# A change to a kernel

A Trainium2 kernel in raw Bass. Each change is traced through the code before it is run; then its result is given, and at the end why.

## The inputs

The reference program's inputs, by name, type and shape:

~~~text
x: float32 [100000, 128]
src: int32 [50000]
dst: int32 [50000]
edge_attr_16: float32 [50000, 16]
edge_weight: float32 [50000]
L0_gnn_Ws: float32 [3, 128, 128]
L0_gnn_bs: float32 [3, 128]
L0_gnn_gammas: float32 [3, 128]
L0_gnn_betas: float32 [3, 128]
L1_gnn_wpool1: float32 [128, 128]
L1_gnn_bpool1: float32 [128]
L1_gnn_wself1: float32 [128, 128]
L1_gnn_weve1: float32 [128, 128]
L1_gnn_wconv1: float32 [2]
L1_gnn_bconv1: float32 [1]
L1_gnn_bias1: float32 [128]
L1_gnn_wpool2: float32 [128, 128]
L1_gnn_bpool2: float32 [128]
L1_gnn_wself2: float32 [128, 128]
L1_gnn_weve2: float32 [128, 128]
L1_gnn_wconv2: float32 [2]
L1_gnn_bconv2: float32 [1]
L1_gnn_bias2: float32 [128]
L2_gnn_W1_l: float32 [128, 128]
L2_gnn_W1_r: float32 [128, 128]
L2_gnn_b1: float32 [128]
L2_gnn_W2_l: float32 [128, 128]
L2_gnn_W2_r: float32 [128, 128]
L2_gnn_b2: float32 [128]
L3_gnn_Wl: float32 [128, 128]
L3_gnn_bl: float32 [128]
L3_gnn_Wr: float32 [128, 128]
L3_gnn_br: float32 [128]
L3_gnn_We: float32 [16, 128]
L3_gnn_att: float32 [4, 32]
L3_gnn_bias: float32 [128]
L3_gnn_gamma: float32 [128]
L3_gnn_beta: float32 [128]
~~~

## The kernel

This version passes the check below. Parts that the changes do not touch are left out, as marked.

~~~python
from contextlib import ExitStack
import concourse.bass as bass
from concourse import mybir
F32 = mybir.dt.float32
I32 = mybir.dt.int32
U8 = mybir.dt.uint8
ALU = mybir.AluOpType
ACT = mybir.ActivationFunctionType
AX = mybir.AxisListType
P = 128
D = 128
T = 8
H = 4
CH = P * T
HALF = CH // 2
BN_EPS = 1e-5
LN_EPS = 1e-5
BIG = 3.0e38
FAR = 1 << 20
# ... lines 20 to 25 stand in the diff
        self.node_chunks = -(-n_nodes // CH)
        self.edge_chunks = -(-n_edges // CH)
        self.edge_tiles = self.edge_chunks * T
        self.edges_padded = self.edge_chunks * CH
        self.node_pairs, self.edge_pairs = self.node_chunks // 2, self.edge_chunks // 2
        assert self.node_chunks % 2 == 0 and self.edge_chunks % 2 == 1 and self.edge_pairs > 2
# ... lines 32 to 34 left out
    def rows(self, c):
        return self.last_rows if isinstance(c, int) and c == self.node_chunks - 1 else P
def used_before(c, lag):
    return not isinstance(c, int) or c >= lag
def sweep(eng, chunks, full, step, peeled=1):
# ... lines 40 to 46 left out
def node_rows(t, c, sh):
    if isinstance(c, int) and c == sh.node_chunks - 1:
        part = t[0:sh.last_nodes, :]
    elif isinstance(c, int):
        part = t[sh.n - CH * (c + 1):sh.n - CH * c, :]
    else:
        part = t[bass.ds((sh.n - CH) - c * CH, CH), :]
    return part.rearrange("(p j) f -> p j f", j=T)
class Phase:
    def __init__(self, nc, name):
        self.nc, self.name, self.stack, self.sems = nc, name, ExitStack(), []
# ... lines 58 to 64 left out
    def sb(self, name, shape, dt=F32):
        return self.stack.enter_context(self.nc.sbuf_tensor(f"{self.name}_{name}", shape, dt))
    def ps(self, name, shape):
        return self.stack.enter_context(self.nc.psum_tensor(f"{self.name}_{name}", shape, F32))
    def sem(self, name):
        s = self.nc.alloc_semaphore(f"{self.name}_{name}")
        self.sems.append(s)
        return s
# ... lines 73 to 93 left out
def load_constants(nc, a, k):
# ... lines 95 to 107 left out
    rows = {"gcn_b0": a["L0_gnn_bs"][0], "gcn_b1": a["L0_gnn_bs"][1], "gcn_b2": a["L0_gnn_bs"][2],
            "eve_b1": a["L1_gnn_bias1"], "eve_b2": a["L1_gnn_bias2"], "eve_r1": a["L1_gnn_bias1"], "eve_r2": a["L1_gnn_bias2"],
            "sage_b1": a["L2_gnn_b1"], "sage_b2": a["L2_gnn_b2"],
            "gat_b": a["L3_gnn_bias"], "blb_row": a["L3_gnn_bl"], "gat_gamma": a["L3_gnn_gamma"], "gat_beta": a["L3_gnn_beta"]}
    heads, width = a["L3_gnn_att"].shape
    with Phase(nc, "const") as ph:
# ... lines 114 to 117 left out
        psum = [ph.ps(f"turn{i}", [P, 512]) for i in range(2)]
        eve_ps = ph.ps("eve", [P, 512])
        loaded = ph.sem("loaded")
        cleared = ph.sem("cleared")
        ident_made = ph.sem("ident_made")
        turned_ps = ph.sem("turned_ps")
        turned_sb = ph.sem("turned_sb")
# ... lines 125 to 130 stand in the diff
        loads += [(k[n][:, 0:1], w.rearrange("(f o) -> f o", o=1)) for n, w in columns.items()]
        loads += [(k[n][:, :], w.partition_broadcast(P)) for n, w in rows.items()]
        for i in (1, 2):
            loads += [(k[f"wconv{i}"][:, :], a[f"L1_gnn_wconv{i}"].partition_broadcast(P)),
                      (k[f"bconv{i}"][:, :], a[f"L1_gnn_bconv{i}"].partition_broadcast(P))]
        with nc.Block() as block:
            @block.sync
            def _(sp):
                sp.wait_ge(cleared, 7)
                for out, src in loads:
                    sp.dma_start(out, src).then_inc(loaded, 16)
            @block.gpsimd
            def _(pool):
                pool.memset(k["ident"][:, :], 0.0).then_inc(cleared, 1)
# ... lines 145 to 151 left out
                pool.affine_select(out=k["ident"][:, :], in_=k["ident"][:, :], compare_op=ALU.not_equal,
                                   fill=1.0, base=0, pattern=[[-1, P]], channel_multiplier=1).then_inc(ident_made, 1)
                pool.affine_select(out=k["flip"][:, :], in_=k["flip"][:, :], compare_op=ALU.not_equal,
                                   fill=1.0, base=1 - P, pattern=[[1, P]], channel_multiplier=1).then_inc(ident_made, 1)
                pool.wait_ge(ident_made, 2)
            @block.tensor
            def _(pe):
                pe.wait_ge(loaded, 16 * len(loads))
                pe.wait_ge(ident_made, 1)
                for i, n in enumerate(turned):
                    if i >= 2:
                        pe.wait_ge(turned_sb, i - 1)
                    pe.transpose(psum[i % 2][:, 0:D], raw[n][:, :], k["ident"][:, :]).then_inc(turned_ps, 1)
                pe.wait_ge(relu_done, 2)
                pe.wait_ge(turned_sb, len(turned))
                for i in (1, 2):
                    pe.matmul(eve_ps[:, (i - 1) * D:i * D], relu_bm[:, i - 1, :], k[f"eve{i}"][:, :],
# ... lines 169 to 174 stand in the diff
                for i in (1, 2):
                    dve.tensor_scalar(relu_b[:, i - 1:i], k[f"bconv{i}"][:, :], 0.0, None, ALU.max).then_inc(misc, 1)
# ... lines 177 to 196 left out
def edge_rows_load(eng, out, src, sh, lag, sem):
# ... lines 198 to 200 left out
    part = P - first
# ... lines 202 to 206 left out
    rest = sh.edge_tiles - groups * P
# ... lines 208 to 210 left out
def index_tables(nc, a, k, dram, sh):
# ... lines 212 to 214 left out
    with Phase(nc, "index") as ph:
        ints = {n: ph.sb(f"int_{n}", [P, groups, P], I32) for n in ("src", "dst", "prev")}
        flts = {n: ph.sb(f"flt_{n}", [P, groups, P]) for n in ("src", "dst", "prev", "ew", "same", "place", "near")}
# ... lines 218 to 230 left out
        loaded = ph.sem("loaded")
# ... lines 232 to 244 left out
        with nc.Block() as block:
# ... lines 246 to 284 left out
            def _(dve):
# ... lines 286 to 296 left out
                for i, n in enumerate(order):
# ... lines 298 to 306 left out
                    if i < 3:
                        dve.wait_ge(rows_turned, i + 1)
                        rows, bank = (dst_rows, ew_rows, mask_rows)[i], rows_ps[i % 2]
# ... lines 310 to 321 left out
            def _(pe):
                def turn_rows(i):
# ... lines 324 to 327 left out
                    for g, r in enumerate(rows_of):
                        mm = pe.transpose(rows_ps[i % 2][0:r, g, :], tab[:, g * P:g * P + r], k["ident"][:, :])
# ... lines 330 to 352 left out
        self.scale = ph.sb(f"{name}_scale", [P, T])
# ... lines 354 to 400 left out
        self.ph, self.k, self.sums_dram, self.sh, self.table, self.out = ph, k, dram["sums_gat"], sh, table, out
        self.sums, self.x, self.z1, self.z2, self.o = (
            [ph.sb(f"{n}{b}", [P, T, D]) for b in range(2)] for n in ("sums", "x", "z1", "z2", "o"))
# ... lines 404 to 415 left out
        ph, sh = self.ph, self.sh
# ... lines 417 to 436 left out
    def norm1(self, act, m, b, between=None):
# ... lines 438 to 551 left out
    def __init__(self, ph, name, slots, newton=False, copies=1):
# ... lines 553 to 556 left out
        self.scale = [ph.sb(f"{name}_scale{i}", [P, slots]) for i in range(copies)]
        self.shift = [ph.sb(f"{name}_shift{i}", [P, slots]) for i in range(copies)]
        self.step = ph.sem(f"{name}_step")
# ... lines 560 to 571 left out
        base, t, scale, eps = turn * self.steps, self.tmp, self.scale[copy], LN_EPS
# ... lines 573 to 590 left out
        base, t, scale = turn * self.steps, self.tmp, self.scale[copy]
# ... lines 592 to 609 left out
        self.sh, self.streams, self.out_dram = sh, streams, out
    def __enter__(self):
        super().__enter__()
        self.buf = {n: [self.sb(f"in_{n}{b}", [P, T, D]) for b in range(2)] for n in self.streams}
# ... lines 614 to 618 left out
        def step(c, b, q):
            n = self.sh.rows(c)
            for name, src in self.streams.items():
                if used_before(c, 2):
                    for sem, per in free[name]:
                        sp.wait_ge(sem, per * (c - 1))
                        sp.sem_inc(self.gate, 1)
                sp.dma_start(self.buf[name][b][0:n, :, :], node_rows(src, c, self.sh)).then_inc(self.landed[name][b], 16)
# ... lines 627 to 629 left out
    def have(self, eng, name, b, q):
        eng.wait_ge(self.landed[name][b], 16 * q + 16)
# ... lines 632 to 639 left out
        scaled, z_done = ph.sem("scaled"), ph.sem("z_done")
# ... lines 641 to 715 left out
def merged_sweep(eng, k, sh, edge_unit, node_unit, first_behind=2):
# ... lines 717 to 749 left out
def wait_from(eng, sem, n):
    if not isinstance(n, int) or n > 0:
        eng.wait_ge(sem, n)
class Conv(Phase):
    def __init__(self, nc, name, k, dram, sh, table, sums, out, streams, turn_banks, out_banks, fill=None, wide=D):
# ... lines 755 to 757 left out
        self.k, self.dram, self.sh, self.table, self.out_dram, self.streams = k, dram, sh, table, out, streams
        self.node_sums, self.turn_banks, self.out_banks = sums, turn_banks, out_banks
    def __enter__(self):
        super().__enter__()
        self.rows = [self.sb(f"rows{b}", [P, T, self.wide]) for b in range(4)]
# ... lines 763 to 769 left out
        self.e_turn = [self.ps(f"e_turn{i}", [P, HALF]) for i in range(self.turn_banks)]
        self.e_out = [self.ps(f"e_out{i}", [P, HALF]) for i in range(self.out_banks)]
        self.e_turned, self.e_turn_read = self.sem("e_turned"), self.sem("e_turn_read")
        self.e_multiplied, self.e_out_read = self.sem("e_multiplied"), self.sem("e_out_read")
        self.n_bank = [self.ps(f"n_bank{i}", [P, HALF]) for i in range(4)]
        self.n_turned, self.n_turn_read = self.sem("n_turned"), self.sem("n_turn_read")
        self.n_multiplied, self.n_out_read = self.sem("n_multiplied"), self.sem("n_out_read")
        self.buf = {n: [self.sb(f"in_{n}{b}", [P, T, D]) for b in range(2)] for n in self.streams}
        self.landed = {n: self.pair(f"landed_{n}") for n in self.streams}
        self.used = {n: self.sem(f"used_{n}") for n in self.streams if n != "y"}
        self.nodeT = self.sb("nodeT", [P, 4, HALF])
        self.nodes_turned = self.sem("nodes_turned")
        self.finished = self.sem("finished")
# ... lines 783 to 786 left out
        for sem, n in semaphores:
# ... lines 788 to 791 left out
        sh, k = self.sh, self.k
# ... lines 793 to 816 left out
        def step(q, s):
            c = 8 * q + s
            if not isinstance(c, int) or c + 2 < sh.edge_chunks:
                if used_before(c, 6):
                    pool.wait_ge(self.scattered[(s + 2) % 4], (2 * q + ((s - 6) // 4 + 1)) * (16 * T))
                    pool.sem_inc(self.gate, 1)
                copy_indices(c + 2, (s + 2) % 8)
            gather(c, s)
            if s % 2:
                for back in (5, 4):
                    if used_before(c, back):
                        scatter(c - back, (s - back) % 8)
# ... lines 829 to 842 left out
    def turn_half(self, pe, j, par, q, i, free):
        b, g = 2 * par + i // 2, 4 * j + i
        if i % 2 == 0:
            pe.wait_ge(self.gathered[b], 16 * T * q + 16 * T)
        wait_from(pe, free, g - self.turn_banks + 1)
        bank = self.e_turn[i % self.turn_banks]
        for n in range(H):
            mm = pe.transpose(bank[:, n * P:(n + 1) * P], self.rows[b][:, H * (i % 2) + n, 0:D], self.k["ident"][:, :])
        mm.then_inc(self.e_turned, 1)
    def multiply_half(self, pe, j, i, lhs, weight):
        g = 4 * j + i
        wait_from(pe, self.e_out_read, g - self.out_banks + 1)
        bank = self.e_out[i % self.out_banks]
        for n in range(H):
            mm = pe.matmul(bank[:, n * D:(n + 1) * D], lhs[:, n * P:(n + 1) * P], weight[:, :], start=True, stop=True)
# ... lines 858 to 891 left out
    def have(self, eng, name, m, b):
        eng.wait_ge(self.landed[name][b], 16 * m + 16)
    def turn_nodes(self, pe, m):
        for i in range(4):
            n = self.sh.rows(m * 2 + i // 2)
            if i % 2 == 0:
                self.have(pe, "y", m, i // 2)
            pe.wait_ge(self.n_out_read, 4 * m + i + 1)
            for t in range(H):
# ... lines 901 to 915 stand in the diff
            n = self.sh.rows(m * 2 + i // 2)
            act.wait_ge(self.n_turned, 4 * m + i + 1)
# ... lines 918 to 921 left out
            src = self.n_bank[i][:, :].rearrange("p (t n) -> p t n", n=P)[:, :, 0:n]
            if scale_shift is None:
                act.activation(out, src, ACT.Copy).then_inc(self.n_turn_read, 1)
            else:
                act.activation(out, src, ACT.Identity, bias=scale_shift[:, 1:2], scale=scale_shift[:, 0:1]).then_inc(self.n_turn_read, 1)
    def node_out(self, i, n=P):
        return self.n_bank[i][0:n, :].rearrange("p (t f) -> p t f", f=D)
    def multiplied_node(self, eng, m, i):
        eng.wait_ge(self.n_multiplied, 4 * m + i + 5)
    def read_node(self, eng, m, i):
        eng.wait_ge(self.n_out_read, 4 * m + i + 5)
    def store_before(self, act, m, out):
        act.wait_ge(self.finished, 2 * m + 2)
# ... lines 935 to 954 left out
def scan_start(eng, done, states, g, i):
    if isinstance(g, int) and g == 0:
        return 0.0
    eng.wait_ge(done, g)
    return states[:, (i - 1) % states.shape[1], HALF - 1:HALF]
class GcnEdges:
# ... lines 961 to 972 stand in the diff
            self.groups = -(-sh.edge_tiles // P)
            self.tail = sh.edge_tiles - (self.groups - 1) * P
# ... lines 975 to 978 left out
    def sync(self, sp, j, par, q, halves, back):
        for b in range(halves // 2):
            if not isinstance(j, int) or j >= 1:
                sp.wait_ge(self.weighted, 4 * j + 2 * b - 2)
                sp.sem_inc(self.ph.gate, 1)
            sp.dma_start(self.w_all[b][:, :], self.weights[bass.ds(j * (2 * CH) + b * CH, CH)].partition_broadcast(P)).then_inc(self.w_in[b], 16)
# ... lines 985 to 996 stand in the diff
                r = self.tail if g == self.groups - 1 else P
                mm = pe.transpose(bank[0:r, g * P:(g + 1) * P], self.w_tab[:, g * P:g * P + r], self.ph.k["ident"][:, :])
            mm.then_inc(self.w_turned, 1)
    def take_src_dinv(self, act, j, par, q, halves):
        for b in range(halves // 2):
            act.wait_ge(self.ph.gathered[2 * par + b], 16 * T * q + 16 * T)
            act.activation(self.src_dinv[:, bass.ds(j * (2 * T) + b * T, T)], self.ph.rows[2 * par + b][:, :, D], ACT.Copy).then_inc(self.ph.src_taken, 1)
    def sync_end(self, sp):
        if self.scale_shift is not None:
# ... lines 1006 to 1012 left out
    def make_weights(self, dve):
        dve.wait_ge(self.ph.src_taken, self.ph.sh.edge_chunks)
        dve.tensor_tensor(self.w_tab[:, :], self.src_dinv[:, :], self.ph.k["ew_tab"][:, :], ALU.mult).then_inc(self.w_made, 1)
    def weights_to_rows(self, dve):
        dve.wait_ge(self.w_turned, 1)
        found = self.ph.e_turn[0][:, :].rearrange("p (g e) -> p g e", e=P)
        dve.tensor_copy(self.w_rows[:, 0:self.groups - 1, :], found[:, 0:self.groups - 1, :])
        dve.tensor_copy(self.w_rows[0:self.tail, self.groups - 1, :], found[0:self.tail, self.groups - 1, :]).then_inc(self.w_in_rows, 1)
    def scalar(self, act, j, par, q, halves, back):
        ph, ss = self.ph, self.scale_shift
        if ss is None:
            self.take_src_dinv(act, j, par, q, halves)
# ... lines 1025 to 1047 stand in the diff
        if making:
            self.make_weights(dve)
        if back:
            wait_from(dve, ph.e_out_read, 4 * j - 4)
            dve.tensor_copy(self.scales[:, 0:back * H], ph.k["dinv_slot"][:, bass.ds((j - 1) * (2 * T), back * H)]).then_inc(self.scales_set, 1)
        for i in range(4):
# ... lines 1054 to 1056 left out
            if i < back:
                dve.wait_ge(ph.e_multiplied, g - 3)
                dve.wait_ge(self.scales_set, j)
                result_of_tiles(dve, ph, par, q, i, self.scales, self.bias)
            if i < halves:
# ... lines 1062 to 1068 stand in the diff
    par, q = before(par, q)
    ph.result_free(dve, par, q, i)
    for t in range(H):
        ins = dve.scalar_tensor_tensor(out=ph.result_half(par, i)[:, t, :], in0=ph.edge_out(i)[:, t, :],
                                       scalar=scales[:, i * H + t:i * H + t + 1], in1=bias[:, :], op0=ALU.mult, op1=ALU.add)
    ins.then_inc(ph.e_out_read, 1)
class EveEdges:
    def __init__(self, ph, no):
# ... lines 1077 to 1089 stand in the diff
        pass
    def tensor(self, pe, j, par, q, halves, back):
        ph = self.ph
# ... lines 1093 to 1130 stand in the diff
            wait_from(act, self.pooled_ps, g - 1)
            act.activation(self.xT[:, i % 2, :], ph.e_turn[i % ph.turn_banks][:, :], ACT.Copy).then_inc(ph.e_turn_read, 1)
        def begin(i):
            g = 4 * j + i
            wait_from(act, self.lo_done, g - 1)
            act.sem_inc(ph.gate, 1)
            act.activation(self.begin[:, i % 2, :], ph.k["same_run"][:, bass.ds(j * (4 * HALF) + i * HALF, HALF)], ACT.Copy,
                           bias=BIG, scale=-BIG).then_inc(self.begun, 1)
# ... lines 1139 to 1153 stand in the diff
            dve.wait_ge(ph.e_multiplied, 4 * jj + i + 1)
            ph.result_free(dve, p, n, i)
            dve.tensor_tensor(ph.result_half(p, i), ph.edge_out(i), spread_slots(self.bias[:, :], [P, H, D]), ALU.add).then_inc(ph.e_out_read, 1)
        def result_before(i):
            if i:
                result(j, par, q, i - 1)
            elif back:
                result(j - 1, *before(par, q), back - 1)
        def scans(i):
            g = 4 * j + i
# ... lines 1164 to 1189 stand in the diff
class SageEdges:
    def __init__(self, ph, weight, bias):
        self.ph, self.weight, self.bias = ph, weight, bias
        self.sums = ph.sb("sums", [P, 4, HALF])
        self.scales = ph.sb("e_scales", [P, 2 * T])
        self.summed, self.scales_set = ph.sem("summed"), ph.sem("e_scales_set")
# ... lines 1196 to 1199 left out
    def tensor(self, pe, j, par, q, halves, back):
        for i in range(4):
            if i < halves:
                self.ph.turn_half(pe, j, par, q, i, self.summed)
            if i < back:
                pe.wait_ge(self.summed, 4 * j + i - 3)
# ... lines 1206 to 1209 left out
        ph = self.ph
# ... lines 1211 to 1222 left out
                dve.tensor_tensor_scan(self.sums[:, i, :], ph.k["same_run"][:, bass.ds(j * (4 * HALF) + i * HALF, HALF)],
                                       ph.e_turn[i % ph.turn_banks][:, :], start, ALU.mult, ALU.add).then_inc(self.summed, 1)
class GcnNodes:
    def __init__(self, ph, no, scale_shift, next_scale_shift, as_rows):
        self.ph, self.no, self.scale_shift, self.next_ss, self.as_rows = ph, no, scale_shift, next_scale_shift, as_rows
        k = ph.k
        self.last = no == 2
        self.weight = k[f"gcn{no}"]
        self.res = "x0" if "x0" in ph.streams else "y"
        if self.res == "y":
            ph.used["y"] = ph.sem("used_y")
        self.res_b = [ph.sb(f"res_b{b}", [P, T, D]) for b in range(2)]
# ... lines 1235 to 1249 left out
        ph = self.ph
        ph.turn_nodes(pe, m)
        ph.multiply_nodes(pe, m, self.weight, lambda: self.add_gram(pe, m, (P, P)))
    def add_gram(self, pe, m, rows):
        for b in range(2):
            pe.wait_ge(self.ph.finished, 2 * m + b + 1)
            for t in range(T):
                mm = pe.matmul(self.gram[:, 0:D + 1], self.y1[b][0:rows[b], t, 0:D], self.y1[b][0:rows[b], t, :], start=False,
# ... lines 1258 to 1268 left out
        ph = self.ph
        ph.turned_to_sbuf(act, m, self.scale_shift)
        self.finish_scalar(act, m)
    def finish_scalar(self, act, m):
        ph = self.ph
        for b in range(2):
# ... lines 1275 to 1278 left out
            act.activation(self.y1[b][0:n, :, 0:D], self.acc[b][0:n, :, :], ACT.Copy if self.last else ACT.Relu).then_inc(ph.finished, 1)
# ... lines 1280 to 1282 left out
    def vector(self, dve, m, scattered):
        ph, k = self.ph, self.ph.k
        dve.wait_ge(ph.n_out_read, 4 * m + 4)
        for b in range(2):
            n = ph.sh.rows(m * 2 + b)
            column = bass.ds((ph.sh.node_chunks - 1) - m * 2 - b, 1)
# ... lines 1289 to 1296 stand in the diff
            ph.multiplied_node(dve, m, i)
            if i % 2 == 0:
                dve.wait_ge(ph.used[self.res], 2 * m + b + 3)
                dve.sem_inc(ph.used["sums"], 1)
                dve.wait_ge(self.scales_set, 2 * m + b + 1)
                dve.wait_ge(ph.finished, 2 * m + b + 1)
            for t in range(H):
                tt = H * (i % 2) + t
                ins = dve.scalar_tensor_tensor(out=self.acc[b][0:n, tt, :], in0=ph.node_out(i, n)[:, t, :],
                                               scalar=self.scales[b][0:n, tt:tt + 1], in1=self.res_b[b][0:n, tt, :],
                                               op0=ALU.mult, op1=ALU.add)
            ins.then_inc(ph.n_out_read, 1)
# ... lines 1309 to 1315 left out
    def vector_end(self, dve):
        ph, k, sh = self.ph, self.ph.k, self.ph.sh
        gamma, beta = k[f"gamma{self.no}"], k[f"beta{self.no}"]
        mean, sq, var, m2, root = (self.small[:, i:i + 1] for i in range(5))
        ss, step, gram = self.next_ss, self.bn_step, self.gram
        dve.wait_ge(self.gram_done, sh.node_chunks + 3)
        dve.tensor_tensor(self.diag[:, :], gram[:, 0:D], k["ident"][:, :], ALU.mult).then_inc(step, 1)
# ... lines 1323 to 1332 left out
        dve.tensor_tensor(ss[:, 0:1], root, gamma[:, :], ALU.mult).then_inc(step, 1)
        dve.wait_ge(step, 7)
        dve.tensor_tensor(m2, mean, ss[:, 0:1], ALU.mult).then_inc(step, 1)
        dve.wait_ge(step, 8)
        dve.tensor_tensor(ss[:, 1:2], beta[:, :], m2, ALU.subtract).then_inc(step, 1)
        dve.wait_ge(step, 9)
        if self.last:
            for i in range(2):
                dve.tensor_scalar(self.as_rows[2][:, i, :], k["ones"][:, :], ss[:, i:i + 1], None, ALU.mult).then_inc(step, 1)
# ... lines 1342 to 1344 left out
            for i in range(2):
                dve.tensor_copy(self.as_rows[i][:, :], ph.n_bank[0][:, i * D:(i + 1) * D]).then_inc(step, 1)
            dve.wait_ge(step, 14)
class LinearNodes:
# ... lines 1349 to 1357 stand in the diff
    def tensor_start(self, pe):
# ... lines 1359 to 1365 stand in the diff
        for b in range(2):
            dve.memset(self.z[b][:, :, :], 0.0).then_inc(self.z_done, 1)
        if self.finish == "norm":
            dve.wait_ge(self.z_done, 2)
            dve.memset(self.ln.stats[:, :, :], 1.0).then_inc(self.ln.step, 1)
            self.ln.solve_var(dve, 0)
    def vector(self, dve, m, scattered):
# ... lines 1373 to 1406 stand in the diff
            dve.wait_ge(self.ln.ready, m + 1)
            self.ln.solve_var(dve, m + 1)
# ... lines 1409 to 1419 stand in the diff
        self.ph.turned_to_sbuf(act, m)
        self.finish_scalar(act, m)
    def finish_scalar(self, act, m):
        ph = self.ph
        if self.finish == "norm":
            self.ln.take_root(act, m, ph.k["ln_eps"])
            act.wait_ge(self.ln.ready, m + 1)
        for b in range(2):
            n = ph.sh.rows((m - 1) * 2 + b)
            ph.out_free(act, m, b)
# ... lines 1430 to 1438 stand in the diff
    with nc.Block() as block:
        @block.gpsimd
# ... lines 1441 to 1464 left out
def gcn_conv(nc, k, dram, sh, name, no, table, x0, out, scale_shift, next_scale_shift, as_rows=None, fill=None):
    sums = dram["sums_gcn%d" % no]
# ... lines 1467 to 1470 left out
    with Conv(nc, name, k, dram, sh, gathered, sums, out, streams, turn_banks=2, out_banks=1, fill=fill, wide=wide) as ph:
        run_conv(nc, ph, GcnEdges(ph, k[f"gcn{no}"], k[f"gcn_b{no}"], scale_shift),
                 GcnNodes(ph, no, scale_shift, next_scale_shift, as_rows))
def eve_conv(nc, k, dram, sh, name, no, table, out, finish, x0=None, fill=None):
    sums = dram["sums_eve%d" % no]
    streams = {"y": table, "sums": sums} | ({"x0": x0} if x0 is not None else {})
    with Conv(nc, name, k, dram, sh, table, sums, out, streams, turn_banks=1, out_banks=1, fill=fill) as ph:
        run_conv(nc, ph, EveEdges(ph, no), LinearNodes(ph, k[f"self{no}"], finish))
def sage_conv(nc, k, dram, sh, name, no, table, out, finish, x0=None, fill=None):
    sums = dram["sums_sage%d" % no]
    streams = {"y": table, "sums": sums} | ({"x0": x0} if x0 is not None else {})
    with Conv(nc, name, k, dram, sh, table, sums, out, streams, turn_banks=2, out_banks=2, fill=fill) as ph:
        run_conv(nc, ph, SageEdges(ph, k[f"sage_l{no}"], k[f"sage_b{no}"]), LinearNodes(ph, k[f"sage_r{no}"], finish))
class Degrees(Phase):
    def __init__(self, nc, k, dram, sh, x, out, fill):
        super().__init__(nc, "deg")
        self.k, self.dram, self.sh, self.x_dram, self.out_dram = k, dram, sh, x, out
# ... lines 1488 to 1492 left out
        self.sums = [self.sb(f"sums{b}", [2, CH]) for b in range(2)]
# ... lines 1494 to 1505 left out
        self.summed, self.turned = self.sem("summed"), self.sem("turned")
# ... lines 1507 to 1522 left out
        sh, k = self.sh, self.k
# ... lines 1524 to 1526 left out
        def step(q, s):
            c, b = 8 * q + s, s % 4
            if not isinstance(c, int) or c + 2 < sh.edge_chunks:
                if used_before(c, 6):
                    pool.wait_ge(self.scattered[(s + 2) % 4], (2 * q + ((s - 6) // 4 + 1)) * (16 * T))
                    pool.sem_inc(self.gate, 1)
                copy_places(c + 2, (s + 2) % 8)
            pool.wait_ge(self.place_set, c + 1)
            pool.sem_inc(self.gate, 1)
            pool.wait_ge(self.deg_ready, c + 1)
            pool.sem_inc(self.gate, 1)
            for t in range(T):
                pool.indirect_dma_start(self.dram["degree"][:, :], bass.IndirectOffsetOnAxis(self.place_slot[s][:, t:t + 1], 0),
                                        self.deg_slot[b][:, t:t + 1], None, bounds_check=nodes_end,
                                        oob_is_err=False).then_inc(self.scattered[b], 16)
# ... lines 1542 to 1564 left out
        sh = self.sh
# ... lines 1566 to 1581 left out
    def tensor(self, pe, j, par, q, halves, back):
        for i in range(halves // 2):
# ... lines 1584 to 1589 left out
            for t in range(T):
                mm = pe.transpose(self.sums_bank[i][:, t, :], self.sums[i][:, t * P:(t + 1) * P], self.k["ident"][0:2, 0:2])
# ... lines 1592 to 1602 left out
        dve.tensor_tensor_scan(self.sums[i][:, :], self.k["same_run"][0:2, bass.ds(c * CH, CH)],
                               self.pairs[par][:, i * CH:(i + 1) * CH], start, ALU.mult, ALU.add).then_inc(self.summed, 1)
# ... lines 1605 to 1639 left out
        sh = self.sh
# ... lines 1641 to 1662 left out
        sh, k = self.sh, self.k
# ... lines 1664 to 1712 left out
class GatConv(Phase):
    def __init__(self, nc, name, a, k, dram, sh, table):
        super().__init__(nc, name)
        self.k, self.sh, self.table, self.attr_dram = k, sh, table, a["edge_attr_16"]
# ... lines 1717 to 1732 left out
        self.begin, self.fall, self.prob, self.num, self.den = (
            [self.sb(f"{n}{i}", [P, HALF]) for i in range(2)] for n in ("begin", "fall", "prob", "num", "den"))
# ... lines 1735 to 1784 left out
        def step(q, s):
            c = 8 * q + s
            if not isinstance(c, int) or c + 2 < sh.edge_chunks:
                if used_before(c, 6):
                    pool.wait_ge(self.scattered[(s + 2) % 4], (2 * q + ((s - 6) // 4 + 1)) * (16 * T))
                    pool.sem_inc(self.gate, 1)
                copy_indices(c + 2, (s + 2) % 8)
            gather(c, s)
            if used_before(c, 4):
                scatter(c - 4, (s + 4) % 8)
# ... lines 1795 to 1904 left out
    def scalar(self, act, j, par, q, halves, back):
# ... lines 1906 to 1926 left out
        def begin(i):
# ... lines 1928 to 1932 left out
            act.activation(self.begin[i % 2][:, :], k["same_run"][:, bass.ds((j - 1) * (2 * CH) + i * HALF, HALF)], ACT.Copy,
                           bias=-BIG, scale=BIG).then_inc(self.begun, 1)
# ... lines 1935 to 2055 left out
def build(nc, a, out):
# ... lines 2057 to 2070 left out
    with ExitStack() as ctx:
        k = {}
        early = ctx.enter_context(ExitStack())
        def keep(name, shape, dt=F32, stack=ctx):
            k[name] = stack.enter_context(nc.sbuf_tensor(f"k_{name}", shape, dt))
# ... lines 2076 to 2079 left out
        for n in ("gamma0", "gamma1", "gamma2", "beta0", "beta1", "beta2", "bpool1", "bpool2", "bl", "br", "blr", "att",
                  "bconv1", "bconv2", "ln_eps"):
            keep(n, [P, 1])
        for n in ("wconv1", "wconv2", "bn1", "bn2", "bn3"):
            keep(n, [P, 2])
        keep("first_dst", [1, 1], I32)
        keep("ready", [1, sh.edge_pairs + 1], I32)
        keep("edge_idx", [P, sh.edge_chunks + 1, 2, T], I32)
        keep("dst_idx", [P, sh.edge_tiles + T], I32)
        keep("same_run", [P, sh.edges_padded], U8)
        for n in ("pool1", "self1", "eve1", "pool2", "self2", "eve2", "sage_l1", "sage_r1", "sage_l2", "sage_r2", "gcn0", "gcn1", "gcn2",
                  "gcn_b0", "gcn_b1", "gcn_b2", "eve_b1", "eve_b2", "eve_r1", "eve_r2", "eve_c1", "eve_c2", "sage_b1", "sage_b2",
# ... lines 2092 to 2097 stand in the diff
        keep("dinv_sq", [P, sh.node_chunks, T], stack=early)
        load_constants(nc, a, k)
        index_tables(nc, a, k, dram, sh)
# ... lines 2101 to 2130 left out
~~~

## The check

Each version is built for the chip and then run in the instruction-level simulator with its race detector on. The run must end, and the outputs must be finite and agree with the reference within bounds. A version can fail by a data race, a semaphore race, a deadlock, NaN or inf, wrong values, a read of memory that it has not written, or a refusal by the build. The simulator fills memory that was never written with NaN and refuses most reads of bytes that still belong to an earlier tile.

## Change 1, to the kernel above

~~~diff
--- before.py
+++ after.py
@@ -20,6 +20,7 @@
 LOW = 2
 PACE = 2
 WIDE = D + 4
+PIECE = 2
 class Shapes:
     def __init__(self, n_nodes, n_edges):
         self.n, self.e = n_nodes, n_edges
@@ -125,6 +126,7 @@
         relu_done = ph.sem("relu_done")
         eve_const = ph.sem("eve_const")
         misc = ph.sem("misc")
+        mix_made = ph.sem("mix_made")
         loads = [(raw[n][:, :], w) for n, w in turned.items()]
         loads += [(k[n][0:w.shape[0], :], w) for n, w in plain.items()]
         loads += [(k["gat_e"][t * n_attr:(t + 1) * n_attr, t, :], a["L3_gnn_We"]) for t in range(T)]
@@ -169,6 +171,12 @@
                               start=True, stop=True).then_inc(eve_const, 1)
             @block.vector
             def _(dve):
+                dve.wait_ge(loaded, 16 * len(loads))
+                dve.wait_ge(ident_made, 1)
+                for i in (1, 2):
+                    for m in range(2):
+                        dve.tensor_scalar(k[f"mix{i}"][:, m, :], k["ident"][:, :], k[f"wconv{i}"][:, m:m + 1], None, ALU.mult).then_inc(mix_made, 1)
+                dve.wait_ge(mix_made, 4)
                 for i, n in enumerate(turned):
                     dve.wait_ge(turned_ps, i + 1)
                     dve.tensor_copy(k[n][:, :], psum[i % 2][:, 0:D]).then_inc(turned_sb, 1)
@@ -901,15 +909,22 @@
                 mm = pe.transpose(self.n_bank[i][:, t * P:t * P + n], self.buf["y"][i // 2][0:n, H * (i % 2) + t, :],
                                   self.k["ident"][0:n, 0:n])
             mm.then_inc(self.n_turned, 1)
-    def multiply_nodes(self, pe, m, weight, between=None):
+    def multiply_nodes(self, pe, m, weight, between=None, add=None):
         for i in range(4):
             if i == 2 and between:
                 between()
             n = self.sh.rows(m * 2 + i // 2)
             pe.wait_ge(self.n_turn_read, 4 * m + i + 1)
+            if add:
+                if i % 2 == 0:
+                    self.have(pe, add, m, i // 2)
+                half = self.buf[add][i // 2][0:n, H * (i % 2):H * (i % 2) + H, :]
+                mm = pe.matmul(self.n_bank[i][0:n, :], self.k["ident"][0:n, 0:n], half.rearrange("p t f -> p (t f)"), start=True, stop=False)
+                if i % 2:
+                    mm.then_inc(self.used[add], 1)
             for t in range(H):
                 mm = pe.matmul(self.n_bank[i][0:n, t * D:(t + 1) * D], self.nodeT[:, i, t * P:t * P + n], weight[:, :],
-                               start=True, stop=True)
+                               start=not add, stop=not add or t == H - 1)
             mm.then_inc(self.n_multiplied, 1)
     def turned_to_sbuf(self, act, m, scale_shift=None):
         for i in range(4):
@@ -961,12 +976,10 @@
     def __init__(self, ph, weight, bias, scale_shift):
         self.ph, self.weight, self.bias, self.scale_shift = ph, weight, bias, scale_shift
         self.w_all = [ph.sb(f"w_all{b}", [P, CH]) for b in range(2)]
-        self.hT = ph.sb("hT", [P, 2, HALF])
         self.sums = ph.sb("sums", [P, 4, HALF])
         self.scales = ph.sb("e_scales", [P, 2 * T])
         self.w_in = ph.pair("w_in")
         self.weighted, self.summed, self.scales_set = ph.sem("weighted"), ph.sem("summed"), ph.sem("e_scales_set")
-        self.turn_free = self.weighted if scale_shift is None else ph.e_turn_read
         self.weights = ph.dram["edge_w" if scale_shift else "edge_ew"]
         if scale_shift is None:
             sh = ph.sh
@@ -985,12 +998,12 @@
     def tensor(self, pe, j, par, q, halves, back):
         for i in range(4):
             if i < halves:
-                self.ph.turn_half(pe, j, par, q, i, self.turn_free)
+                self.ph.turn_half(pe, j, par, q, i, self.summed)
             if i < back:
                 pe.wait_ge(self.summed, 4 * j + i - 3)
                 self.ph.multiply_half(pe, j - 1, i, self.sums[:, i, :], self.weight)
         if halves == 0 and self.scale_shift is None:
-            pe.wait_ge(self.weighted, 2 * self.ph.sh.edge_chunks)
+            pe.wait_ge(self.summed, 2 * self.ph.sh.edge_chunks)
             pe.wait_ge(self.w_made, 1)
             bank = self.ph.e_turn[0]
             for g in range(self.groups):
@@ -1025,23 +1038,17 @@
             return
         for i in range(halves):
             g = 4 * j + i
+            bank = ph.e_turn[i % ph.turn_banks]
             act.wait_ge(ph.e_turned, g + 1)
-            wait_from(act, self.summed, g - 1)
-            act.activation(self.hT[:, i % 2, :], ph.e_turn[i % ph.turn_banks][:, :], ACT.Identity, bias=ss[:, 1:2],
-                           scale=ss[:, 0:1]).then_inc(ph.e_turn_read, 1)
+            act.activation(bank[:, :], bank[:, :], ACT.Identity, bias=ss[:, 1:2], scale=ss[:, 0:1]).then_inc(ph.e_turn_read, 1)
     def weigh(self, dve, j, i):
         ph, g = self.ph, 4 * j + i
         w = self.w_all[i // 2][:, i % 2 * HALF:(i % 2 + 1) * HALF]
         if i % 2 == 0:
             dve.wait_ge(self.w_in[i // 2], 16 * j + 16)
-        if self.scale_shift is None:
-            dve.wait_ge(ph.e_turned, g + 1)
-            wait_from(dve, self.summed, g - 1)
-            src = ph.e_turn[i % ph.turn_banks][:, :]
-        else:
-            dve.wait_ge(ph.e_turn_read, g + 1)
-            src = self.hT[:, i % 2, :]
-        dve.tensor_tensor(self.hT[:, i % 2, :], src, w, ALU.mult).then_inc(self.weighted, 1)
+        bank = ph.e_turn[i % ph.turn_banks]
+        dve.wait_ge(ph.e_turned if self.scale_shift is None else ph.e_turn_read, g + 1)
+        dve.tensor_tensor(bank[:, :], bank[:, :], w, ALU.mult).then_inc(self.weighted, 1)
     def vector(self, dve, j, par, q, halves, back):
         ph = self.ph
         making = halves == 0 and self.scale_shift is None
@@ -1062,7 +1069,7 @@
                 dve.wait_ge(self.weighted, g + 1)
                 start = scan_start(dve, self.summed, self.sums, g, i)
                 dve.tensor_tensor_scan(self.sums[:, i, :], ph.k["same_run"][:, bass.ds(j * (4 * HALF) + i * HALF, HALF)],
-                                       self.hT[:, i % 2, :], start, ALU.mult, ALU.add).then_inc(self.summed, 1)
+                                       ph.e_turn[i % ph.turn_banks][:, :], start, ALU.mult, ALU.add).then_inc(self.summed, 1)
         if making:
             self.weights_to_rows(dve)
 def result_of_tiles(dve, ph, par, q, i, scales, bias):
@@ -1077,13 +1084,13 @@
         k = ph.k
         self.ph = ph
         self.wpool, self.weve, self.bpool = k[f"pool{no}"], k[f"eve{no}"], k[f"bpool{no}"]
-        self.wconv, self.bconv, self.bias = k[f"wconv{no}"], k[f"bconv{no}"], k[f"eve_r{no}"]
-        self.xT, self.begin, self.pT, self.hi, self.lo = (ph.sb(n, [P, 2, HALF]) for n in ("xT", "begin", "pT", "hi", "lo"))
+        self.mix_w, self.bconv, self.bias = k[f"mix{no}"], k[f"bconv{no}"], k[f"eve_r{no}"]
+        self.xT, self.begin, self.hi, self.lo = (ph.sb(n, [P, 2, HALF]) for n in ("xT", "begin", "hi", "lo"))
         self.mix = ph.sb("mix", [P, 4, HALF])
-        self.pool_ps = [ph.ps(f"pool{i}", [P, HALF]) for i in range(2)]
+        self.bank = [ph.ps(f"pool{i}", [P, HALF]) for i in range(2)]
         self.pooled_ps, self.pooled, self.begun = ph.sem("pooled_ps"), ph.sem("pooled"), ph.sem("begun")
         self.hi_done, self.lo_done = ph.sem("hi_done"), ph.sem("lo_done")
-        self.lo_scaled, self.mixed, self.mix_relu = ph.sem("lo_scaled"), ph.sem("mixed"), ph.sem("mix_relu")
+        self.mixed, self.mix_relu = ph.sem("mixed"), ph.sem("mix_relu")
     def sync(self, sp, j, par, q, halves, back):
         pass
     def sync_end(self, sp):
@@ -1093,38 +1100,45 @@
         def pool(i):
             g = 4 * j + i
             pe.wait_ge(ph.e_turn_read, g + 1)
-            wait_from(pe, self.pooled, g - 1)
-            pe.matmul(self.pool_ps[i % 2][:, :], self.wpool[:, :], self.xT[:, i % 2, :], start=True, stop=True).then_inc(self.pooled_ps, 1)
+            wait_from(pe, self.mix_relu, g - 1)
+            pe.matmul(self.bank[i % 2][:, :], self.wpool[:, :], self.xT[:, i % 2, :], start=True, stop=True).then_inc(self.pooled_ps, 1)
+        def mix(jj, i):
+            g = 4 * jj + i
+            pe.wait_ge(self.hi_done, g + 1)
+            pe.wait_ge(self.lo_done, g + 1)
+            pe.matmul(self.bank[i % 2][:, :], self.mix_w[:, 0, :], self.hi[:, i % 2, :], start=True, stop=False)
+            pe.matmul(self.bank[i % 2][:, :], self.mix_w[:, 1, :], self.lo[:, i % 2, :], start=False, stop=True).then_inc(self.mixed, 1)
         def multiply(jj, i):
             pe.wait_ge(self.mix_relu, 4 * jj + i + 1)
             ph.multiply_half(pe, jj, i, self.mix[:, i, :], self.weve)
-        def multiply_before(i):
+        def before_half(step, i):
             if i:
-                multiply(j, i - 1)
+                step(j, i - 1)
             elif back:
-                multiply(j - 1, back - 1)
+                step(j - 1, back - 1)
         if halves:
             ph.turn_half(pe, j, par, q, 0, ph.e_turn_read)
         for i in range(halves):
+            before_half(mix, i)
+            if i + 1 < halves and i:
+                ph.turn_half(pe, j, par, q, i + 1, ph.e_turn_read)
+            before_half(multiply, i)
             if i == 0:
                 pool(0)
-            if i + 1 < halves:
-                ph.turn_half(pe, j, par, q, i + 1, ph.e_turn_read)
-            multiply_before(i)
+                if halves > 1:
+                    ph.turn_half(pe, j, par, q, 1, ph.e_turn_read)
             if i + 1 < halves:
                 pool(i + 1)
         if halves == 0:
-            multiply_before(0)
+            before_half(mix, 0)
+            before_half(multiply, 0)
     def scalar(self, act, j, par, q, halves, back):
         ph = self.ph
         def relu(jj, i):
-            act.wait_ge(self.mixed, 4 * jj + i + 1)
-            act.activation(self.mix[:, i, :], self.mix[:, i, :], ACT.Relu).then_inc(self.mix_relu, 1)
-        def relu_before(i):
-            if i:
-                relu(j, i - 1)
-            elif back:
-                relu(j - 1, back - 1)
+            g = 4 * jj + i
+            act.wait_ge(self.mixed, g + 1)
+            wait_from(act, ph.e_multiplied, g - 3)
+            act.activation(self.mix[:, i, :], self.bank[i % 2][:, :], ACT.Relu, bias=self.bconv[:, 0:1]).then_inc(self.mix_relu, 1)
         def copy(i):
             g = 4 * j + i
             act.wait_ge(ph.e_turned, g + 1)
@@ -1139,15 +1153,17 @@
         def pool(i):
             g = 4 * j + i
             act.wait_ge(self.pooled_ps, g + 1)
-            wait_from(act, self.hi_done, g - 1)
-            act.activation(self.pT[:, i % 2, :], self.pool_ps[i % 2][:, :], ACT.Relu, bias=self.bpool[:, 0:1]).then_inc(self.pooled, 1)
+            act.activation(self.bank[i % 2][:, :], self.bank[i % 2][:, :], ACT.Relu, bias=self.bpool[:, 0:1]).then_inc(self.pooled, 1)
         for i in range(halves):
+            if i == 0 and back:
+                relu(j - 1, back - 1)
             copy(i)
             begin(i)
             pool(i)
-            relu_before(i)
-        if halves == 0:
-            relu_before(0)
+            if i:
+                relu(j, i - 1)
+        if halves == 0 and back:
+            relu(j - 1, back - 1)
     def vector(self, dve, j, par, q, halves, back):
         ph = self.ph
         def result(jj, p, n, i):
@@ -1164,26 +1180,14 @@
             dve.wait_ge(self.pooled, g + 1)
             start = scan_start(dve, self.hi_done, self.hi, g, i)
             wait_from(dve, self.mixed, g - 1)
-            dve.tensor_tensor_scan(self.hi[:, i % 2, :], ph.k["same_run"][:, bass.ds(j * (4 * HALF) + i * HALF, HALF)], self.pT[:, i % 2, :],
+            dve.tensor_tensor_scan(self.hi[:, i % 2, :], ph.k["same_run"][:, bass.ds(j * (4 * HALF) + i * HALF, HALF)], self.bank[i % 2][:, :],
                                    start, ALU.mult, ALU.max).then_inc(self.hi_done, 1)
             dve.wait_ge(self.begun, g + 1)
             start = scan_start(dve, self.lo_done, self.lo, g, i)
-            wait_from(dve, self.lo_scaled, g - 1)
-            dve.tensor_tensor_scan(self.lo[:, i % 2, :], self.begin[:, i % 2, :], self.pT[:, i % 2, :], start, ALU.add,
+            dve.tensor_tensor_scan(self.lo[:, i % 2, :], self.begin[:, i % 2, :], self.bank[i % 2][:, :], start, ALU.add,
                                    ALU.min).then_inc(self.lo_done, 1)
-        def mix(i):
-            g = 4 * j + i
-            wait_from(dve, ph.e_multiplied, g - 3)
-            dve.wait_ge(self.lo_done, g + 1)
-            dve.tensor_scalar(self.mix[:, i, :], self.lo[:, i % 2, :], self.wconv[:, 1:2], self.bconv[:, 0:1], ALU.mult,
-                              ALU.add).then_inc(self.lo_scaled, 1)
-            dve.wait_ge(self.lo_scaled, g + 1)
-            dve.wait_ge(self.hi_done, g + 1)
-            dve.scalar_tensor_tensor(out=self.mix[:, i, :], in0=self.hi[:, i % 2, :], scalar=self.wconv[:, 0:1], in1=self.mix[:, i, :],
-                                     op0=ALU.mult, op1=ALU.add).then_inc(self.mixed, 1)
         for i in range(halves):
             scans(i)
-            mix(i)
             result_before(i)
         if halves == 0:
             result_before(0)
@@ -1289,8 +1293,10 @@
             dve.tensor_copy(self.scales[b][:, :], k["dinv_sq"][:, column, :].rearrange("p o t -> p (o t)")).then_inc(self.scales_set, 1)
             ph.have(dve, self.res, m, b)
             ph.have(dve, "sums", m, b)
-            dve.tensor_tensor(self.res_b[b][0:n, :, :], ph.buf[self.res][b][0:n, :, :], ph.buf["sums"][b][0:n, :, :],
-                              ALU.add).then_inc(ph.used[self.res], 1)
+            for t in range(0, T, PIECE):
+                ins = dve.tensor_tensor(self.res_b[b][0:n, t:t + PIECE, :], ph.buf[self.res][b][0:n, t:t + PIECE, :],
+                                        ph.buf["sums"][b][0:n, t:t + PIECE, :], ALU.add)
+            ins.then_inc(ph.used[self.res], 1)
         for i in range(4):
             b = i // 2
             n = ph.sh.rows(m * 2 + b)
@@ -1349,9 +1355,7 @@
     def __init__(self, ph, weight, finish):
         self.ph, self.weight, self.finish = ph, weight, finish
         self.z, self.o = ([ph.sb(f"{n}{b}", [P, T, D]) for b in range(2)] for n in ("z", "o"))
-        if finish == "norm":
-            self.part = [ph.sb(f"part{b}", [P, T, D]) for b in range(2)]
-        self.z_done, self.gated = ph.sem("z_done"), ph.sem("gated")
+        self.z_done = ph.sem("z_done")
         if finish == "norm":
             self.ln = Norm(ph, "ln", 2 * T)
         self.grants = [(ph.nodes_turned, 2)] + [(ph.used[n], 2) for n in ph.used] + [(s, 16) for s in ph.stored]
@@ -1359,7 +1363,7 @@
         pass
     def tensor(self, pe, m, scattered):
         self.ph.turn_nodes(pe, m)
-        self.ph.multiply_nodes(pe, m, self.weight)
+        self.ph.multiply_nodes(pe, m, self.weight, add="x0" if self.finish == "norm" else None)
     def tensor_end(self, pe):
         pass
     def vector_start(self, dve):
@@ -1373,34 +1377,21 @@
         ph = self.ph
         norm = self.finish == "norm"
         self.finish_vector(dve, m)
-        if norm:
-            dve.wait_ge(ph.n_out_read, 4 * m + 4)
-            for b in range(2):
-                n = ph.sh.rows(m * 2 + b)
-                ph.have(dve, "sums", m, b)
-                ph.have(dve, "x0", m, b)
-                dve.tensor_tensor(self.part[b][0:n, :, :], ph.buf["sums"][b][0:n, :, :], ph.buf["x0"][b][0:n, :, :],
-                                  ALU.add).then_inc(ph.used["sums"], 1)
         for i in range(4):
             b = i // 2
             n = ph.sh.rows(m * 2 + b)
             half = slice(H * (i % 2), H * (i % 2) + H)
             ph.multiplied_node(dve, m, i)
             if i % 2 == 0:
-                if norm:
-                    dve.wait_ge(ph.used["sums"], 2 * m + b + 3)
-                    dve.sem_inc(ph.used["x0"], 1)
-                else:
-                    ph.have(dve, "sums", m, b)
+                ph.have(dve, "sums", m, b)
                 dve.wait_ge(ph.finished, 2 * m + b + 1)
-            rest = self.part[b] if norm else ph.buf["sums"][b]
-            dve.tensor_tensor(self.z[b][0:n, half, :], ph.node_out(i, n), rest[0:n, half, :], ALU.add).then_inc(ph.n_out_read, 1)
+            dve.tensor_tensor(self.z[b][0:n, half, :], ph.node_out(i, n), ph.buf["sums"][b][0:n, half, :], ALU.add).then_inc(ph.n_out_read, 1)
             if i % 2:
                 ph.read_node(dve, m, i)
+                dve.sem_inc(ph.used["sums"], 1)
                 if norm:
                     ins = self.ln.take(dve, self.z[b], n, b * T)
                 else:
-                    dve.sem_inc(ph.used["sums"], 1)
                     dve.sem_inc(self.z_done, 1)
         if norm:
             ins.then_inc(self.ln.step, 1)
@@ -1409,11 +1400,6 @@
     def finish_vector(self, dve, m):
         if self.finish == "norm":
             self.ln.solve_scale(dve, m)
-        if self.finish == "swish":
-            for b in range(2):
-                n = self.ph.sh.rows((m - 1) * 2 + b)
-                dve.wait_ge(self.gated, 2 * m + b + 1)
-                dve.tensor_tensor(self.o[b][0:n, :, :], self.o[b][0:n, :, :], self.z[b][0:n, :, :], ALU.mult).then_inc(self.ph.finished, 1)
     def vector_end(self, dve):
         pass
     def scalar(self, act, m, scattered):
@@ -1430,9 +1416,8 @@
             if self.finish == "norm":
                 self.ln.apply(act, self.o[b], self.z[b], n, b * T).then_inc(ph.finished, 1)
             else:
-                f, done = (ACT.Relu, ph.finished) if self.finish == "relu" else (ACT.Sigmoid, self.gated)
                 act.wait_ge(self.z_done, 2 * m + b + 1)
-                act.activation(self.o[b][0:n, :, :], self.z[b][0:n, :, :], f).then_inc(done, 1)
+                act.activation(self.o[b][0:n, :, :], self.z[b][0:n, :, :], ACT.Relu if self.finish == "relu" else ACT.Silu).then_inc(ph.finished, 1)
         ph.store_before(act, m, self.o)
 def run_conv(nc, ph, edges, nodes):
     k, sh = ph.k, ph.sh
@@ -2092,6 +2077,8 @@
                   "gat_b", "bn_scale_row", "bn_shift_row"):
             keep(n, [P, D], stack=early)
         keep("zeros", [P, D + 1], stack=early)
+        for n in ("mix1", "mix2"):
+            keep(n, [P, 2, D], stack=early)
         keep("bn_cols", [P, 2, D], stack=early)
         for n in ("ew_tab", "inv_count", "dinv_slot"):
             keep(n, [P, sh.edge_tiles], stack=early)
~~~

### Trace

1. The diff in order.
 - `PIECE = 2` is new.
 - The constants phase gains semaphore `mix_made` and four DVE products into `k["mix1"]`, `k["mix2"]`.
 - `multiply_nodes` gains `add`: an identity matmul into `n_bank[i]`, then accumulating matmuls.
 - `GcnEdges` drops `hT` and works in place in `e_turn`. Its turn gate becomes `summed`.
 - `EveEdges` drops `pT`, reuses each pool bank for the mixture, and reorders PE and ACT.
 - `GcnNodes` splits one add into four.
 - `LinearNodes` drops `part` and `gated`, adds x0 on PE, and uses `ACT.Silu`.
 - `build` keeps two `[P, 2, D]` tensors in `early`.

2. Who writes the mix operands first? `dve.wait_ge(loaded, 16 * len(loads))` covers `wconv`, and `ident_made >= 1` covers the identity, whose `affine_select` is the first of two on the Pool queue. Output, input and the `[P, 1]` scalar are SBUF fp32. Four increments meet `mix_made, 4`. PE waits on nothing DVE delays except `turned_sb`, and DVE needs only loads and Pool here, so no cycle arises. The mix tensors share the `early` stack with `eve1` and `pool1`, so they live equally long. They cost 2 KiB per partition, while Eve loses 4 KiB of `pT`. The total cannot be formed.

3. GCN in place: can PE overwrite an unread bank? With two banks, `turn_half` waits `summed >= g - 1`. At g=0 and 1 there is no wait; at g=2 it needs 1, the scan of half 0, same bank; at g=9 it needs 8, the scan of half 7. With scale and shift, ACT waits `e_turned, g + 1`, DVE waits `e_turn_read, g + 1`, and the scan waits `weighted, g + 1`. Each bank has one owner at a time. The multiply takes one tensor from PSUM and `w` from SBUF and writes fp32, which the Trainium skill allows.

4. Can the later gate stall GCN? For half i, PE needs scan g-2. Before that scan DVE may wait for `e_multiplied` of (j-1, i-2), which PE issued before `turn_half(i)`. At the end PE waits `summed >= 2 * edge_chunks`, exactly the number of scans. DVE issued them in earlier units, ahead of `make_weights`. Lines 1054 to 1056, where `weigh` must be called, are left out and unchanged. The count holds.

5. Eve banks, g=0: `pool(0)` writes bank 0, ACT rectifies it in place after `pooled_ps >= 1`, and both scans follow `pooled >= 1`. `mix` waits `hi_done >= 1` and `lo_done >= 1` and overwrites bank 0. ACT reads it after `mixed >= 1`. At g=2, `pool` waits `mix_relu >= 1`, so half 0 has left the bank. At g=6 it needs 5, half 4. The removed `hi_done` wait on ACT is replaced by this chain. ACT, DVE and PE never meet in one bank.

6. Are `hi`, `lo`, `begin` and `mix` free when reused? Scan g waits `mixed >= g - 1`, so mix g-2 has read both; this wait precedes the lo scan too. `begin` waits `lo_done >= g - 1`. The write to `mix[:, i]` waits `e_multiplied >= g - 3`, the multiply of g-4. The scan start reads the other slot's last column after `hi_done >= g`. All four close.

7. Eve order, middle unit j:
 - PE: turn 0, mix 4j-1, multiply 4j-1, pool 0, turn 1, pool 1, mix 0, turn 2, multiply 0, pool 2.
 - ACT: relu 4j-1, copy 0, begin 0, pool 0, copy 1, begin 1, pool 1, relu 0, copy 2.
 - DVE: scans 0, result 4j-1, scans 1, result 0.

 ACT's first relu needs mix 4j-1, whose scans were issued in unit j-1. `turn 2` needs copy 1, already ahead of relu 0. `multiply 0` needs relu 0 and the read of result 4j-1, both reachable. `pool 2` needs copy 2, after relu 0. No cycle appears.

8. Ends of Eve: with `halves=0, back=0` nothing runs. In the first unit `before_half` at i=0 does nothing. With `halves=2`, turn 1 is issued under `halves > 1`, and i=1 gives mix 0 and multiply 0. The closing unit has `back=2`: mix and multiply of (j-1, 1) on PE and `relu(j - 1, 1)` on ACT. Every half is mixed once.

9. Values: `mix_w[:, m, :]` is diagonal, so lhsT.T @ rhs scales channel p by wconv[m]. `start=True` then `start=False` on one whole bank gives w0*hi + w1*lo, and ACT adds `bconv` before Relu. Does the BIG in `begin` leak? At a run start min(BIG + state, p) is p, and inside a run `begin` is 0. The products stay finite, so zeros in the diagonal are harmless.

10. Node x0 on PE: identity `[n, n]` and moving `[n, 512]` fill `n_bank[i]`, one 2 KiB bank. The Trainium skill says a matmul without `first_mm` adds where the bit is set, and the identity matmul set every column for these n rows. The four weight matmuls add at their own 128 columns. With `add=None`, `start` is True and `stop` is True, as formerly. On hardware the missing stops on t=0..2 do not matter, since the Trainium skill says `last_mm` has no observable effect. ACT's read of the turned bank is closed by `n_turn_read, 4 * m + i + 1`.

11. Is the x0 slot freed properly? `have` at i=0 and i=2 waits `landed >= 16m + 16`. `used["x0"]` rises at i=1 and i=3, one per slot as the removed `sem_inc` did; matmuls complete in order, so the even half is read too. Does waiting for the x0 load on SP block PE? DVE already waited on the sums and x0 in the same unit, so any edge work they need is issued earlier. The sweep's body is left out.

12. Removed `part` block: its `n_out_read, 4 * m + 4` wait protected `part`. `z` keeps `finished, 2 * m + b + 1`, and `have(dve, "sums", m, b)` now always runs. `used["sums"]` rises after `read_node` shows both adds of the slot complete; two per m, matching the grant arithmetic.

13. Swish: ACT waits `z_done` and writes `o` after `out_free`. `finished` now comes from ACT alone, and DVE's wait on it covers the z read. Silu equals z times sigmoid and is a listed function. Whether the simulator evaluates it cannot be read here.

14. GCN pieces at t = 0, 2, 4, 6 cover all eight slots. The last carries the increment on the strict FIFO Vector queue, and the reader waits `2 * m + b + 3`.

15. Forecast: no fault found. The riskiest new access is the mix matmul over a bank the scans read, closed by `pe.wait_ge(self.hi_done, g + 1)` and `pe.wait_ge(self.lo_done, g + 1)`. Residual risk lies in Silu support, the left-out sweep, and space.

Verdict before the run: it passes the check (chance of passing: 83 in 100).

### Result

The version passed the check. It also gave the right result on a Trainium2 chip.

## Why change 1 passed

A near version failed with a data race:

~~~text
PsumBankConflict: PSUM bank conflict (core 0): PE WRITE(m4_pool0) and the earlier DVE READ(m4_pool0) both use PSUM bank 6, partitions 0-31, and nothing orders them: the earlier instruction is DVE instruction #7672 and engine PE is only synchronized with DVE instructions through #7671.
[cut]
~~~

From that version to this one:

~~~diff
--- before.py
+++ after.py
@@ -1106,6 +1106,6 @@
             g = 4 * jj + i
             pe.wait_ge(self.hi_done, g + 1)
+            pe.wait_ge(self.lo_done, g + 1)
             pe.matmul(self.bank[i % 2][:, :], self.mix_w[:, 0, :], self.hi[:, i % 2, :], start=True, stop=False)
-            pe.wait_ge(self.lo_done, g + 1)
             pe.matmul(self.bank[i % 2][:, :], self.mix_w[:, 1, :], self.lo[:, i % 2, :], start=False, stop=True).then_inc(self.mixed, 1)
         def multiply(jj, i):
~~~

The riskiest edit is reusing the pool banks. `self.bank[i % 2]` holds the pooled values, both scans read it, and `mix` then writes the mixture over it. The hi scan increments `hi_done` and the lo scan, issued after it on DVE, increments `lo_done`. The first matmul of `mix` takes only `self.hi` as its moving operand, yet its output overwrites a bank that the lo scan also reads. So the wait for the lo scan must stand before it, and here `pe.wait_ge(self.lo_done, g + 1)` does.

The near version put that wait between the two matmuls. Its message says PE's write to `m4_pool0` follows DVE read #7672, while PE is synchronized with DVE only through #7671. These are likely the lo scan and the hi scan before it; the message does not name them. The rule, from the message and from the PSUM skill page, is that two engines' accesses to one bank and quadrant must be ordered.

After `mix`, ACT waits `mixed` before reading the bank, and the next `pool` on that bank waits `wait_from(pe, self.mix_relu, g - 1)`. That completes the bank's cycle: at g=2 it needs one relu, that of half 0.

The trace in hindsight. The forecast was right. Step 5 decided it, by requiring both `hi_done` and `lo_done` before `mix` overwrites bank 0, and step 15 named that same access and both closing waits. Step 2 is too strong in saying that PE waits on nothing DVE delays except `turned_sb`: PE also waits `relu_done, 2`, whose increments stand in left-out lines, while DVE computes `relu_b` in the printed ones. The pass shows that no deadlock came of it. Steps 4, 11 and 15 lean in part on left-out lines: the call of `weigh`, the sweep's body and the space total. The pass settles for the check the doubts about Silu in the simulator, the added x0 wait and the space. The separate chip run also gave the right result.

To carry over. When a matmul's output takes over a PSUM bank that another engine still reads as input, check that waits for every reader of the old contents stand before the first matmul that writes the bank, not merely before the matmul that uses a given reader's result.
